# A change to a kernel

A Trainium2 kernel in raw Bass. Each change is traced through the code before it is run; then its result is given, and at the end why.

## The inputs

From the reference program:

~~~python
kernel_name = 'mk_flamingo_gated_d1_seqx_r4_45ef9e'
~~~

The reference program's inputs, by name, type and shape:

~~~text
x: float32 [4, 512, 512]
ctx_1024: float32 [4, 512, 256]
g_xattn: float32 [1]
g_ffn: float32 [1]
L0_xattn_in_proj_w: float32 [512, 256]
L0_xattn_conv_w: float32 [512, 1, 4]
L0_xattn_conv_b: float32 [512]
L0_xattn_x_proj_w: float32 [48, 512]
L0_xattn_dt_proj_w: float32 [512, 16]
L0_xattn_dt_proj_b: float32 [512]
L0_xattn_A_log: float32 [512, 16]
L0_xattn_D: float32 [512]
L0_ffn_w1: float32 [2048, 512]
L0_ffn_w2: float32 [2048, 512]
L0_ffn_w3: float32 [512, 2048]
~~~

## The kernel

This version passes the check below. Parts that the changes do not touch are left out, as marked.

~~~python
from contextlib import ExitStack
import concourse.bass as bass
from concourse import mybir
from concourse.alu_op_type import AluOpType as ALU
ACT = mybir.ActivationFunctionType
AX = mybir.AxisListType
F32 = mybir.dt.float32
BF16 = mybir.dt.bfloat16
U8 = mybir.dt.uint8
P = 128
NB, L, DM = 4, 512, 512
DC = 256
NS, RANK = 16, 16
NE = DM // P
KC = DC // P
FF = 2048
KF = FF // P
NCH = FF // 512
TAPS = 4
WCOLS = DM * FF // P
GN = 2
STEPS = NS // GN
NH = 4
MAGIC = 12582912.0
SMALL_E = 0.015625
POOL_M1 = (3, 4, 6, 7)
class Line:
    def __init__(self, sem, book, name):
        self.sem, self.marks, self.per = sem, book.setdefault(name, {}), book.get(name + " per turn", 1)
        self.book, self.name = book, name
        self.base = self.n = 0
    def turn(self, index):
        self.base, self.n = index * self.per, 0
        return self
    def did(self, ins, mark=None):
        ins.then_inc(self.sem, 1)
        self.n += 1
        if mark is not None:
            self.marks[mark] = self.n
        self.book[self.name + " per turn"] = max(self.n, self.book.get(self.name + " per turn", 0))
    def own(self, eng):
        eng.wait_ge(self.sem, self.base + self.n)
    def need(self, eng, mark, index):
        eng.wait_ge(self.sem, index * self.per + self.marks.get(mark, 1))
class Chain:
    def __init__(self, lines):
        self.lines = lines
    def need(self, eng, mark, index):
        for ln in self.lines:
            if mark in ln.marks:
                return ln.need(eng, mark, index)
def build(nc, book, x, ctx_t, in_w, xp_w, dt_w, weights, consts, out):
    u_dram = nc.dram_tensor("u_scratch", [NB, P, NE, L], F32).ap()
    dt_dram = nc.dram_tensor("dt_scratch", [NB, P, NE, L], F32).ap()
    du_dram = nc.dram_tensor("du_scratch", [NB, P, NE, L], F32).ap()
    bc_dram = nc.dram_tensor("bc_scratch", [NB, 2 * NS, L], F32).ap()
    with ExitStack() as ctx:
        def sb(name, shape, dt=F32):
            return ctx.enter_context(nc.sbuf_tensor(name, shape, dt))
        def sem(name):
            return ctx.enter_context(nc.semaphore(name))
        def line(name):
            return Line(sem("s_" + name), book, name)
        def chain(engine):
            return Chain([line(f"mlp{n}_{engine}") for n in range(3)])
        wq = sb("wq", [P, 3, WCOLS], BF16)
        arena = sb("arena", [P, 38912])
        cst = sb("cst", [P, 96])
# ... lines 69 to 72 left out
        xres = sb("xres", [P, 2, 512])
        banks = [ctx.enter_context(nc.psum_tensor(f"bank{i}", [P, 512], F32)) for i in range(8)]
        def view(at, *shape):
            n = 1
            for m in shape:
                n *= m
            v = arena[:, at:at + n]
            if len(shape) == 2:
                v = v.rearrange("p (a b) -> p a b", a=shape[0])
            if len(shape) == 3:
                v = v.rearrange("p (a b c) -> p a b c", a=shape[0], b=shape[1])
            return v
# ... lines 85 to 93 left out
        th = [view(33280, 512), view(33792, 512)]
# ... lines 95 to 98 left out
        xin = view(36864, NE, L)
        raw = view(0, 2, WCOLS)
        ctx_sb = view(16384, KC, L)
        ipw = view(17408, KC, DM)
        u2 = view(18432, 2, NE, L)
        dts = view(22528, NE, L)
        dus = view(24576, NE, L)
        ee = view(26624, NE, L)
        ln = view(28672, NE, L)
        poly = view(30720, NE, L)
        mask = view(32768, 512).bitcast(U8).rearrange("p (a b) -> p a b", a=NE)
        xpad = [view(33280, 516), view(33796, 516)]
        acc = [view(34312, 512), view(34824, 512)]
        xd = view(35336, 512)
        dtw = view(35848, DM)
        xpw = view(36360, NE, RANK + 2 * NS)
        cw = cst[:, 0:16].rearrange("p (e k) -> p e k", e=NE)
        cb, dtb, dskip = cst[:, 16:20], cst[:, 20:24], cst[:, 24:28]
        a_neg = cst[:, 28:92].rearrange("p (e n) -> p e n", e=NE)
        gates = cst[:, 92:94]
        col = iter(range(256))
        def small(n=1):
            a = next(col)
            for _ in range(n - 1):
                next(col)
            return sm[:, a:a + n]
        one, magic, nhalf = small(), small(), small(16)
        wsum, wabs, wmean, winv = small(8), small(), small(3), small()
        bn6 = small(24).rearrange("p (a b) -> p a b", a=4)
        mv4 = small(8).rearrange("p (a b) -> p a b", a=4)
        xmv = small(32).rearrange("p (a b) -> p a b", a=16)
        rstd, zbias, rstd_h, zbias_h = small(16), small(16), small(16), small(16)
        gx_h, m1d, m2d, g3d = small(), small(), small(), small()
        st6, mv, am, v1, cfac, amx, ri, cs, sa, sbv, sah, kk, k2 = (
            small(6), small(2), small(), small(), small(), small(), small(), small(), small(), small(),
# ... lines 134 to 136 left out
        d_cst, d_ctx, d_w, d_x = sem("d_cst"), sem("d_ctx"), sem("d_w"), sem("d_x")
        d_bw, d_uw, d_dtw, d_duw = sem("d_bw"), sem("d_uw"), sem("d_dtw"), sem("d_duw")
        d_bc = [sem(f"d_bc{s}") for s in range(STEPS)]
        d_dt = sem("d_dt")
        d_u, d_xin, d_out = sem("d_u"), sem("d_xin"), sem("d_out")
        s_prep, s_prep_a, s_id, s_du, s_xst = (
            sem("s_prep"), sem("s_prep_a"), sem("s_id"), sem("s_du"), sem("s_xst"))
        FV, FA, FP = line("front_vector"), line("front_scalar"), line("front_tensor")
        GV, GA, GP, GG = line("softplus_vector"), line("softplus_scalar"), line("dt_proj_tensor"), line("softplus_pool")
        WV, WA, WP = line("weight_vector"), line("weight_scalar"), line("weight_tensor")
        s_exp, s_m1v, s_m1p, s_scan, s_m2, s_sum, s_seed = (
            sem("s_exp"), sem("s_m1v"), sem("s_m1p"), sem("s_scan"), sem("s_m2"), sem("s_sum"), sem("s_seed"))
        s_dskip, s_z, s_zz, s_g = sem("s_dskip"), sem("s_z"), sem("s_zz"), sem("s_g")
        YV, YP = line("turn_vector"), line("turn_tensor")
        MV, MA, MP, MG = chain("vector"), chain("scalar"), chain("tensor"), chain("pool")
        s_gone = sem("s_gone")
        def plain(eng):
            eng.sem_inc(s_gone, 1)
        def front_tensor(pe, b, a_half=True, b_half=True):
            if b_half:
                FA.need(pe, "xd", b - 1)
                for e in range(NE):
                    GP.did(pe.matmul(banks[3 + e][:, :], dtw[0:RANK, e * P:(e + 1) * P], xd[0:RANK, :],
                                     start=True, stop=True), f"dt{e}")
            if a_half:
                pe.wait_ge(d_ctx, 16 * (b + 1))
                for e in range(NE):
                    if e >= 2:
                        FV.need(pe, f"u{e - 2}", b)
                    for k in range(KC):
                        mm = pe.matmul(banks[e % 2][:, :], ipw[:, k, e * P:(e + 1) * P], ctx_sb[:, k, :],
                                       start=(k == 0), stop=(k == KC - 1))
                    FP.did(mm, f"in{e}")
                for e in range(NE):
                    FV.need(pe, f"u{e}", b)
                    mm = pe.matmul(banks[2][0:RANK + 2 * NS, :], xpw[:, e, :], u2[:, b & 1, e, :],
                                   start=(e == 0), stop=(e == NE - 1))
                FP.did(mm, "xp")
        def front_scalar(act, b, a_half=True, b_half=True):
            def evac(e):
                FP.need(act, f"in{e}", b)
                if e >= 2:
                    FV.need(act, f"u{e - 2}", b)
                act.activation(xpad[e % 2][:, 3:3 + L], banks[e % 2][:, :], ACT.Copy)
                FA.did(act.activation(acc[e % 2], banks[e % 2][:, :], ACT.Identity,
                                      bias=cb[:, e:e + 1], scale=cw[:, e, 3:4]), f"ev{e}")
            def tanh(e):
                FV.need(act, f"conv{e}", b)
                FA.did(act.activation(banks[e % 2][:, :], acc[e % 2], ACT.Tanh), f"th{e}")
            if a_half:
                evac(0)
                evac(1)
            if b_half:
                act.wait_ge(d_dtw, 16 * b)
                act.wait_ge(s_du, b + 1)
                for e in range(NE):
                    GP.need(act, f"dt{e}", b - 1)
                    act.activation(ee[:, e, :], banks[3 + e][:, :], ACT.Abs, bias=dtb[:, e:e + 1])
                    GA.did(act.activation(dts[:, e, :], banks[3 + e][:, :], ACT.Relu,
                                          bias=dtb[:, e:e + 1]), f"relu{e}")
            if a_half:
                tanh(0)
                evac(2)
                tanh(1)
                evac(3)
            if b_half:
                GA.own(act)
                GA.did(act.activation(ee, ee, ACT.Exp, scale=-1.0), "ee")
            if a_half:
                tanh(2)
                tanh(3)
            if b_half:
                GA.own(act)
                GA.did(act.activation(ln, ee, ACT.Ln, bias=one, scale=1.0), "ln")
            if a_half:
                FP.need(act, "xp", b)
                act.wait_ge(d_bw, 16 * (b + 1))
                FA.did(act.activation(xd[0:RANK + 2 * NS, :], banks[2][0:RANK + 2 * NS, :], ACT.Copy), "xd")
        def front_vector_a(v, b):
            def conv(e):
                FA.need(v, f"ev{e}", b)
                for k in (2, 1, 0):
                    if k < 2:
                        FV.own(v)
                    FV.did(v.scalar_tensor_tensor(out=acc[e % 2], in0=xpad[e % 2][:, k:k + L],
                                                  scalar=cw[:, e, k:k + 1], in1=acc[e % 2],
                                                  op0=ALU.mult, op1=ALU.add), f"conv{e}")
            def silu(e):
                FA.need(v, f"th{e}", b)
                if e == 0:
                    v.wait_ge(d_uw, 16 * (b + 2))
                    v.wait_ge(s_du, b + 1)
                FV.did(v.scalar_tensor_tensor(out=u2[:, b & 1, e, :], in0=banks[e % 2][:, :], scalar=1.0,
                                              in1=acc[e % 2], op0=ALU.add, op1=ALU.mult), f"u{e}")
            conv(0)
            conv(1)
            silu(0)
            conv(2)
            silu(1)
            conv(3)
            silu(2)
            silu(3)
            v.wait_ge(d_x, 16 * (b + 1))
            for e in range(NE):
                FV.did(v.bn_stats(bn6[:, e, :], xin[:, e, :]))
            FV.own(v)
            plain(v)
            for e in range(NE):
                FV.did(v.bn_aggr(mv4[:, e, :], bn6[:, e, :]))
            FV.own(v)
            v.tensor_copy(xmv[:, bass.ds(4 * b, 4), :], mv4).then_inc(s_xst, 1)
        def front_vector_b(v, b):
            GA.need(v, "ee", b)
            GV.did(v.tensor_scalar(mask, ee, SMALL_E, None, ALU.is_lt))
            GA.need(v, "ln", b)
            GG.need(v, "poly", b)
            GV.own(v)
            plain(v)
            GV.did(v.copy_predicated(ln, mask, poly))
            GV.own(v)
            GV.did(v.tensor_tensor(dts, dts, ln, ALU.add), "dt")
        def front_pool_b(g, b):
            GA.need(g, "ee", b)
            plain(g)
            GG.did(g.tensor_scalar(poly, ee, 1.0 / 3.0, -0.5, ALU.mult, ALU.add))
            GG.own(g)
            GG.did(g.tensor_tensor(poly, poly, ee, ALU.mult))
            GG.own(g)
            plain(g)
            GG.did(g.tensor_scalar(poly, poly, 1.0, 1.0, ALU.mult, ALU.add))
            GG.own(g)
            GG.did(g.tensor_tensor(poly, poly, ee, ALU.mult), "poly")
            GV.need(g, "dt", b)
            g.wait_ge(d_duw, 16 * (b + 1))
            plain(g)
            g.tensor_tensor(dus, u2[:, b & 1, :, :], dts, ALU.mult).then_inc(s_du, 1)
        WC = WCOLS // 8
        def weight_scalar_sum(act, w):
            WA.turn(w)
            act.wait_ge(d_w, 16 * (w + 1))
            plain(act)
            for c in range(8):
                WA.did(act.activation(wq[:, w, c * WC:(c + 1) * WC], raw[:, w & 1, c * WC:(c + 1) * WC], ACT.Abs,
                                      accum_out=wsum[:, c:c + 1]), "sum")
        def weight_tensor(pe, w):
            WP.turn(w)
            WA.need(pe, "sum", w)
            WP.did(pe.matmul(banks[7][:, 0:8], ones[:, :], wsum, start=True, stop=True), "total")
        def weight_vector_mean(v, w):
            WV.turn(w)
            WP.need(v, "total", w)
            WV.did(v.reduce_sum(wabs, banks[7][:, 0:8], AX.X))
            WV.own(v)
            WV.did(v.tensor_scalar(wabs, wabs, 1.0 / (DM * FF), 1e-5, ALU.mult, ALU.max))
            WV.own(v)
            WV.did(v.tensor_copy(wmean[:, bass.ds(w, 1)], wabs))
            WV.did(v.reciprocal(winv, wabs), "inv")
        def weight_scalar_round(act, w):
            WV.need(act, "inv", w)
            plain(act)
            for c in range(4):
                s = slice(c * 2 * WC, (c + 1) * 2 * WC)
                WA.did(act.activation(raw[:, w & 1, s], raw[:, w & 1, s], ACT.Identity, bias=magic, scale=winv), f"r{c}")
        def weight_vector_clip(v, w):
            for c in range(4):
                s = slice(c * 2 * WC, (c + 1) * 2 * WC)
                WA.need(v, f"r{c}", w)
                WV.did(v.tensor_scalar(raw[:, w & 1, s], raw[:, w & 1, s], MAGIC + 1.0, MAGIC - 1.0, ALU.min, ALU.max))
                WV.own(v)
                WV.did(v.tensor_scalar(wq[:, w, s], raw[:, w & 1, s], MAGIC, None, ALU.subtract), "quant")
        def x_rows(b):
            return x[b].rearrange("(e p) f -> p e f", p=P)
        with nc.Block() as block:
            @block.sync
            def _(sp):
                for d in (d_bw, d_dtw, d_duw):
                    sp.sem_inc(d, 16)
                sp.sem_inc(d_uw, 32)
                sp.sem_inc(s_du, 2)
                sp.dma_start(cst[:, 0:94], consts).then_inc(d_cst, 16)
                sp.dma_start(ctx_sb, ctx_t[0]).then_inc(d_ctx, 16)
                sp.dma_start(ipw, in_w).then_inc(d_cst, 16)
                sp.dma_start(xpw, xp_w).then_inc(d_cst, 16)
                sp.dma_start(dtw[0:RANK, :], dt_w).then_inc(d_cst, 16)
                sp.dma_start(xin, x_rows(0)).then_inc(d_x, 16)
                sp.dma_start(raw[:, 0, :], weights[0]).then_inc(d_w, 16)
                def loads(b):
                    FP.need(sp, "in3", b)
                    sp.dma_start(ctx_sb, ctx_t[b + 1]).then_inc(d_ctx, 16)
                    sp.wait_ge(s_xst, b + 1)
                    sp.dma_start(xin, x_rows(b + 1)).then_inc(d_x, 16)
                def store_a(b):
                    FV.need(sp, "u3", b)
                    plain(sp)
                    sp.dma_start(u_dram[b], u2[:, b & 1, :, :]).then_inc(d_uw, 16)
                    FA.need(sp, "xd", b)
                    sp.dma_start(bc_dram[b], xd[RANK:RANK + 2 * NS, :]).then_inc(d_bw, 16)
                def store_b(b):
                    GV.need(sp, "dt", b)
                    sp.dma_start(dt_dram[b], dts).then_inc(d_dtw, 16)
                    sp.wait_ge(s_du, b + 3)
                    sp.dma_start(du_dram[b], dus).then_inc(d_duw, 16)
                loads(0)
                store_a(0)
                with sp.Fori(0, 2) as b:
                    WA.need(sp, "sum", b)
                    plain(sp)
                    sp.dma_start(raw[:, (b + 1) & 1, :], weights[b + 1]).then_inc(d_w, 16)
                    loads(b + 1)
                    store_a(b + 1)
                    store_b(b)
                    WV.need(sp, "quant", b)
                    plain(sp)
                store_a(3)
                store_b(2)
                store_b(3)
                sp.wait_ge(d_uw, 16 * (NB + 2))
                sp.wait_ge(d_bw, 16 * (NB + 1))
                sp.wait_ge(d_dtw, 16 * (NB + 1))
                sp.wait_ge(d_duw, 16 * (NB + 1))
            @block.gpsimd
            def _(g):
                g.memset(ident[:, :], 0.0).then_inc(s_id, 1)
                g.wait_ge(s_id, 1)
                g.affine_select(out=ident[:, :], in_=ident[:, :], compare_op=ALU.not_equal, fill=1.0,
                                base=0, pattern=[[-1, P]], channel_multiplier=1).then_inc(s_id, 1)
                with g.Fori(0, NB) as b:
                    GG.turn(b)
                    front_pool_b(g, b)
                g.wait_ge(s_xst, NB + 1)
                g.tensor_tensor(rstd, rstd_h, nhalf, ALU.pow).then_inc(s_id, 1)
                g.wait_ge(s_id, 3)
            @block.scalar
            def _(act):
                act.wait_ge(s_prep, 2)
                act.activation(a_neg, a_neg, ACT.Exp).then_inc(s_prep_a, 1)
                act.activation(gates, gates, ACT.Tanh).then_inc(s_prep_a, 1)
                FA.turn(0)
                front_scalar(act, 0, b_half=False)
                with act.Fori(0, 3) as b:
                    FA.turn(b + 1)
                    GA.turn(b)
                    WA.turn(b)
                    front_scalar(act, b + 1)
                    weight_scalar_sum(act, b)
                    weight_scalar_round(act, b)
                GA.turn(3)
                front_scalar(act, 4, a_half=False)
            @block.tensor
            def _(pe):
                pe.wait_ge(d_cst, 64)
                pe.wait_ge(s_prep, 2)
                FP.turn(0)
                front_tensor(pe, 0, b_half=False)
                with pe.Fori(0, 3) as b:
                    FP.turn(b + 1)
                    GP.turn(b)
                    front_tensor(pe, b + 1)
                    weight_tensor(pe, b)
                GP.turn(3)
                front_tensor(pe, 4, a_half=False)
            @block.vector
            def _(v):
                v.memset(one, 1.0)
                v.memset(magic, MAGIC)
                v.memset(nhalf, -0.5)
                v.memset(ones[:, :], 1.0)
                v.memset(xpad[0][:, 0:3], 0.0)
                v.memset(xpad[1][:, 0:3], 0.0).then_inc(s_prep, 1)
                v.wait_ge(d_cst, 64)
                v.tensor_scalar(cst[:, 0:20], cst[:, 0:20], 0.5, None, ALU.mult).then_inc(s_prep, 1)
                v.wait_ge(s_prep, 2)
                FV.turn(0)
                front_vector_a(v, 0)
                with v.Fori(0, 3) as b:
                    FV.turn(b + 1)
                    GV.turn(b)
                    front_vector_a(v, b + 1)
                    front_vector_b(v, b)
                    weight_vector_mean(v, b)
                    weight_vector_clip(v, b)
                v.wait_ge(s_xst, NB)
                v.tensor_scalar(rstd_h, xmv[:, :, 1], 1e-5, None, ALU.add).then_inc(s_xst, 1)
                GV.turn(3)
                front_vector_b(v, 3)
                v.wait_ge(s_prep_a, 2)
                v.tensor_scalar(a_neg, a_neg, -1.0, None, ALU.mult)
                v.tensor_scalar(gx_h, gates[:, 0:1], 0.5, None, ALU.mult)
                v.tensor_scalar(m1d, wmean[:, 0:1], 1.0 / 127.0, None, ALU.mult)
                v.tensor_scalar(m2d, wmean[:, 1:2], 1.0 / 127.0, None, ALU.mult)
                v.scalar_tensor_tensor(out=g3d, in0=wmean[:, 2:3], scalar=1.0 / 127.0, in1=gates[:, 1:2],
                                       op0=ALU.mult, op1=ALU.mult)
                v.wait_ge(s_id, 2)
                v.tensor_copy(ident_b[:, :], ident[:, :])
                v.wait_ge(s_id, 3)
                v.scalar_tensor_tensor(out=zbias, in0=xmv[:, :, 0], scalar=-1.0, in1=rstd,
                                       op0=ALU.mult, op1=ALU.mult).then_inc(s_prep, 1)
                v.wait_ge(s_prep, 3)
                v.tensor_scalar(rstd_h, rstd, 0.5, None, ALU.mult)
                v.tensor_scalar(zbias_h, zbias, 0.5, None, ALU.mult).then_inc(s_prep, 1)
                v.wait_ge(s_prep, 4)
        AHEAD_SCAN, AHEAD_SUM = 2, NH
        N_POOL, N_VEC = len(POOL_M1), STEPS - len(POOL_M1)
        bankY, bankAB, bankT, bankO, bankG = banks[0], banks[1:5], banks[5], banks[6], banks[7]
        bankTb, bankOb = bankT[:, :].bitcast(BF16), bankO[:, :].bitcast(BF16)
        def scanned(eng, k):
            eng.wait_ge(s_scan, k + 1 + AHEAD_SCAN)
        def step_scalar(act, b, q, s):
            k = 32 * b + 8 * q + s
            if s == 0:
                act.wait_ge(d_dt, 32 * (4 * b + q + 1))
                act.wait_ge(d_u, 16 * (4 * b + q + 1))
                plain(act)
                act.activation(ubuf, ubuf, ACT.Copy, scale=dskip[:, bass.ds(q, 1)]).then_inc(s_dskip, 1)
            scanned(act, k - 2)
            plain(act)
            for j in range(GN):
                ins = act.activation(dA[s % 2][:, j, 1:L], dtu[:, q & 1, 0, 1:L], ACT.Exp,
                                     scale=a_neg[:, q, s * GN + j:s * GN + j + 1])
            ins.then_inc(s_exp, 1)
        def m1(eng, b, q, s, done):
            scanned(eng, 32 * b + 8 * q + s - 2)
            if s < 2:
                eng.wait_ge(d_dt, 32 * (4 * b + q + 1))
            eng.wait_ge(d_bc[s], 32 * (b + 1))
            plain(eng)
            eng.tensor_tensor(dBu[s % 2], dtu[:, q & 1, 1, :].unsqueeze(1).to_broadcast([P, GN, L]),
                              bb[:, s * GN:(s + 1) * GN, :], ALU.mult).then_inc(done, 1)
        def step_vector(v, b, q, s):
            k = 32 * b + 8 * q + s
            if s not in POOL_M1:
                m1(v, b, q, s, s_m1v)
                v.wait_ge(s_m1v, N_VEC * (4 * b + q) + len([i for i in range(s + 1) if i not in POOL_M1]))
            else:
                v.wait_ge(s_m1p, N_POOL * (4 * b + q) + len([i for i in POOL_M1 if i <= s]))
            v.wait_ge(s_exp, k + 1)
            v.wait_ge(s_sum, k - NH + 1 + AHEAD_SUM)
            v.tensor_tensor_scan(hh[s % NH].rearrange("p a b -> p (a b)"), dA[s % 2].rearrange("p a b -> p (a b)"),
                                 dBu[s % 2].rearrange("p a b -> p (a b)"), 0.0, ALU.mult, ALU.add).then_inc(s_scan, 1)
        def step_pool(g, b, q, s):
            if s + 1 in POOL_M1:
                m1(g, b, q, s + 1, s_m1p)
            scanned(g, 32 * b + 8 * q + s)
            g.wait_ge(d_bc[s], 32 * (b + 1))
            g.tensor_tensor(hh[s % NH], hh[s % NH], cc[:, s * GN:(s + 1) * GN, :], ALU.mult).then_inc(s_m2, 1)
        def step_tensor(pe, b, q, s):
            k = 32 * b + 8 * q + s
            if s == 0:
                pe.wait_ge(s_dskip, 4 * b + q + 1)
                pe.wait_ge(s_g, 4 * b + q + 1)
                pe.matmul(bankY[:, :], ident[:, :], ubuf, start=True, stop=False).then_inc(s_seed, 1)
            pe.wait_ge(s_m2, k + 1)
            for j in range(GN):
                mm = pe.matmul(bankY[:, :], ident[:, :], hh[s % NH][:, j, :], start=False,
                               stop=(s == STEPS - 1 and j == GN - 1))
            mm.then_inc(s_sum, 1)
        def gate_scalar(act, b, q):
            act.wait_ge(d_xin, 16 * (b + 1))
            i = 4 * b + q
            act.wait_ge(s_g, i + 1)
            plain(act)
            act.activation(th[0], xin[:, q, :], ACT.Identity, bias=zbias[:, bass.ds(i, 1)],
                           scale=rstd[:, bass.ds(i, 1)])
            act.activation(th[1], xin[:, q, :], ACT.Tanh, bias=zbias_h[:, bass.ds(i, 1)],
                           scale=rstd_h[:, bass.ds(i, 1)]).then_inc(s_z, 1)
        def gate_vector(v, b, q):
            i = 4 * b + q
            v.wait_ge(s_z, i + 1)
            v.scalar_tensor_tensor(out=th[1], in0=th[1], scalar=1.0, in1=th[0],
                                   op0=ALU.add, op1=ALU.mult).then_inc(s_zz, 1)
            v.wait_ge(s_zz, i + 1)
            v.wait_ge(s_sum, 8 * i + STEPS + AHEAD_SUM)
            v.tensor_tensor(gbuf[:, q, :], bankY[:, :], th[1], ALU.mult).then_inc(s_g, 1)
        def turn_tensor(pe, b, half):
            for t in (2 * half, 2 * half + 1):
                bank = (bankG, bankO)[t % 2]
                if t >= 2:
                    YV.need(pe, f"x{t - 2}", b)
                for d in range(NE):
                    mm = pe.transpose(bank[:, d * P:(d + 1) * P], gbuf[:, d, t * P:(t + 1) * P], ident[:, :])
                YP.did(mm, f"t{t}")
        def turn_vector(v, b, half):
            for t in (2 * half, 2 * half + 1):
                YP.need(v, f"t{t}", b)
                YV.did(v.scalar_tensor_tensor(out=x2[:, t, :], in0=(bankG, bankO)[t % 2][:, :], scalar=gx_h,
                                              in1=xin[:, t, :], op0=ALU.mult, op1=ALU.add), f"x{t}")
# ... lines 523 to 525 left out
        AT_AB, AT_TH, AT_H, AT_SQ = (8, 9, 11, 12), (11, 12, 14, 15), (11, 12, 14, 15), (13, 14, 16, 17)
        def mlp_vector(v, i, q, at):
            m = MV.lines[at // STEPS]
            def did(ins, mark=None):
                m.did(ins, mark)
                m.own(v)
# ... lines 532 to 589 left out
        def mlp_pool(g, i, at):
            m = MG.lines[at // STEPS]
            if at == 5:
                MV.need(g, "v1", i)
                m.did(g.tensor_tensor(cfac, v1, nhalf[:, 0:1], ALU.pow), "cfac")
            if at == 17:
                MV.need(g, "v2", i)
                m.did(g.tensor_tensor(rh, v2, nhalf[:, 0:1], ALU.pow), "rh")
# ... lines 598 to 626 left out
        def mlp_tensor(pe, i, at, first):
# ... lines 628 to 655 left out
            if at in (20, 21):
# ... lines 657 to 660 left out
                m.did(mm, f"o{half}")
        def quarter(eng_name, eng, b, q, scan=True, gate=True, turn=False, tiles=(True, True, True)):
            i = 4 * b + q - 4
            before = (b - 1, NE - 1) if isinstance(q, int) and q == 0 else (b, q - 1)
# ... lines 665 to 669 left out
                def mlp(event, *more):
                    for age in (2, 1, 0):
                        if tiles[age]:
                            where = [] if eng_name in ("pool", "tensor") else [q if age == 0 else before[1]]
                            event(eng, i - age, *where, s + age * STEPS, *more)
# ... lines 675 to 732 left out
        with nc.Block() as block:
            @block.sync
            def _(sp):
                sp.sem_inc(d_out, 32)
                def load_dt(b, q):
                    sp.dma_start(dtu[:, q & 1, 0, :], dt_dram[b, :, q, :]).then_inc(d_dt, 16)
                    sp.dma_start(dtu[:, q & 1, 1, :], du_dram[b, :, q, :]).then_inc(d_dt, 16)
                def load_u(b, q):
                    sp.dma_start(ubuf, u_dram[b, :, q, :]).then_inc(d_u, 16)
                def load_bc(b, s):
                    for dst, row in ((bb, 0), (cc, NS)):
                        rows = bc_dram[b, row + s * GN:row + (s + 1) * GN, :]
                        sp.dma_start(dst[:, s * GN:(s + 1) * GN, :], rows.unsqueeze(0).to_broadcast([P, GN, L]))\
                            .then_inc(d_bc[s], 16)
                def load_x(b):
                    sp.dma_start(xin, x_rows(b)).then_inc(d_xin, 16)
                def store(i):
                    MV.need(sp, "out", i)
                    plain(sp)
                    sp.dma_start(out.rearrange("b (e p) f -> (b e) p f", p=P)[i],
                                 xres[:, i & 1, :]).then_inc(d_out, 16)
                def seeded(i):
                    sp.wait_ge(s_seed, i + 1)
                def ahead(b, q, nb, nq):
                    scanned(sp, 32 * b + 8 * q + 1)
                    plain(sp)
                    load_dt(nb, nq)
                    seeded(4 * b + q)
                    load_u(nb, nq)
# ... lines 762 to 767 left out
                with sp.Fori(1, NE - 1) as q:
                    ahead(0, q, 0, q + 1)
                def seam(b, stores=True):
                    ahead(b, NE - 1, b + 1, 0)
                    for s in range(STEPS):
                        sp.wait_ge(s_m2, 32 * b + 8 * (NE - 1) + s + 1)
                        load_bc(b + 1, s)
                    if stores:
                        store(4 * b - 3)
                    YV.need(sp, "x3", b)
                    load_x(b + 1)
                    ahead(b + 1, 0, b + 1, 1)
                    if stores:
                        store(4 * b - 2)
# ... lines 782 to 794 left out
                with sp.Fori(4 * NB - 7, 4 * NB) as i:
                    store(i)
                sp.wait_ge(d_out, 16 * (NB * NE + 2))
            @block.scalar
            def _(act):
                all_quarters("scalar", act)
            @block.vector
            def _(v):
                v.sem_inc(s_scan, AHEAD_SCAN)
                v.memset(dA[0][:, :, 0:1], 0.0).then_inc(s_prep, 1)
                v.memset(dA[1][:, :, 0:1], 0.0).then_inc(s_prep, 1)
                v.wait_ge(s_prep, 6)
                all_quarters("vector", v)
            @block.gpsimd
            def _(g):
                all_quarters("pool", g)
            @block.tensor
            def _(pe):
                pe.sem_inc(s_sum, AHEAD_SUM)
                pe.sem_inc(s_g, 1)
                all_quarters("tensor", pe)
def kernel(**inputs):
# ... lines 817 to 819 left out
    def blocks(a, n):
        return np.ascontiguousarray(a.reshape(n, P, -1).transpose(1, 0, 2).reshape(P, -1))
# ... lines 822 to 838 left out
    for _ in range(2):
        nc = bacc.Bacc("TRN2", target_bir_lowering=False, num_devices=1)
        args = [nc.dram_tensor(n, list(a.shape), F32, kind="ExternalInput").ap() for n, a in arrays.items()]
        out = nc.dram_tensor("out", [NB, L, DM], F32, kind="ExternalOutput").ap()
# ... lines 843 to 846 left out
~~~

## The check

Each version is built for the chip and then run in the instruction-level simulator with its race detector on. The run must end, and the outputs must be finite and agree with the reference within bounds. A version can fail by a data race, a semaphore race, a deadlock, NaN or inf, wrong values, a read of memory that it has not written, or a refusal by the build. The simulator fills memory that was never written with NaN and refuses most reads of bytes that still belong to an earlier tile. The race detector takes semaphore waits and drains, with what follows from them, as order. Queue order serves between TensorE's matmuls and transposes, except in the row-tile case below; on another engine it does not order a compute instruction's write after an earlier compute instruction's read, whatever the distance. It also counts as data races, when nothing orders them, two engines on one PSUM bank and 32-partition quadrant, reads included; two matmuls from different row tiles of one tiling mode into one bank and quadrant; and two Pool instructions in which different Q7 cores both read or both write the same 16 partitions, the cores being counted from each operand's start partition. A wait on an engine's compute instruction covers its earlier compute instructions. Most reads of SBUF or PSUM bytes last written under another tensor's name are refused, padding included.

## Change 1, to the kernel above

~~~diff
--- before.py
+++ after.py
@@ -102,16 +102,15 @@
         ipw = view(17408, KC, DM)
         u2 = view(18432, 2, NE, L)
         dts = view(22528, NE, L)
-        dus = view(24576, NE, L)
-        ee = view(26624, NE, L)
-        ln = view(28672, NE, L)
-        poly = view(30720, NE, L)
-        mask = view(32768, 512).bitcast(U8).rearrange("p (a b) -> p a b", a=NE)
-        xpad = [view(33280, 516), view(33796, 516)]
-        acc = [view(34312, 512), view(34824, 512)]
-        xd = view(35336, 512)
-        dtw = view(35848, DM)
-        xpw = view(36360, NE, RANK + 2 * NS)
+        ee = view(24576, NE, L)
+        ln = view(26624, NE, L)
+        poly = view(28672, NE, L)
+        mask = view(30720, 512).bitcast(U8).rearrange("p (a b) -> p a b", a=NE)
+        xpad = [view(31232 + 516 * i, 516) for i in range(NE)]
+        acc = [view(33296 + 512 * i, 512) for i in range(3)] + [xres[:, 0, :]]
+        xd = view(34832, 512)
+        dtw = view(35344, DM)
+        xpw = view(35856, NE, RANK + 2 * NS)
         cw = cst[:, 0:16].rearrange("p (e k) -> p e k", e=NE)
         cb, dtb, dskip = cst[:, 16:20], cst[:, 20:24], cst[:, 24:28]
         a_neg = cst[:, 28:92].rearrange("p (e n) -> p e n", e=NE)
@@ -122,7 +121,7 @@
             for _ in range(n - 1):
                 next(col)
             return sm[:, a:a + n]
-        one, magic, nhalf = small(), small(), small(16)
+        one, nhalf = small(), small(16)
         wsum, wabs, wmean, winv = small(8), small(), small(3), small()
         bn6 = small(24).rearrange("p (a b) -> p a b", a=4)
         mv4 = small(8).rearrange("p (a b) -> p a b", a=4)
@@ -143,7 +142,8 @@
             sem("s_prep"), sem("s_prep_a"), sem("s_id"), sem("s_du"), sem("s_xst"))
         FV, FA, FP = line("front_vector"), line("front_scalar"), line("front_tensor")
         GV, GA, GP, GG = line("softplus_vector"), line("softplus_scalar"), line("dt_proj_tensor"), line("softplus_pool")
-        WV, WA, WP = line("weight_vector"), line("weight_scalar"), line("weight_tensor")
+        TV, TA = line("last_vector"), line("last_scalar")
+        WV, WA, WP, WG = line("weight_vector"), line("weight_scalar"), line("weight_tensor"), line("weight_pool")
         s_exp, s_m1v, s_m1p, s_scan, s_m2, s_sum, s_seed = (
             sem("s_exp"), sem("s_m1v"), sem("s_m1p"), sem("s_scan"), sem("s_m2"), sem("s_sum"), sem("s_seed"))
         s_dskip, s_z, s_zz, s_g = sem("s_dskip"), sem("s_z"), sem("s_zz"), sem("s_g")
@@ -162,7 +162,7 @@
                 pe.wait_ge(d_ctx, 16 * (b + 1))
                 for e in range(NE):
                     if e >= 2:
-                        FV.need(pe, f"u{e - 2}", b)
+                        FA.need(pe, f"ev{e - 2}", b)
                     for k in range(KC):
                         mm = pe.matmul(banks[e % 2][:, :], ipw[:, k, e * P:(e + 1) * P], ctx_sb[:, k, :],
                                        start=(k == 0), stop=(k == KC - 1))
@@ -172,20 +172,12 @@
                     mm = pe.matmul(banks[2][0:RANK + 2 * NS, :], xpw[:, e, :], u2[:, b & 1, e, :],
                                    start=(e == 0), stop=(e == NE - 1))
                 FP.did(mm, "xp")
-        def front_scalar(act, b, a_half=True, b_half=True):
-            def evac(e):
+        def front_scalar(act, b, b_half=True):
+            for e in range(NE):
                 FP.need(act, f"in{e}", b)
-                if e >= 2:
-                    FV.need(act, f"u{e - 2}", b)
-                act.activation(xpad[e % 2][:, 3:3 + L], banks[e % 2][:, :], ACT.Copy)
-                FA.did(act.activation(acc[e % 2], banks[e % 2][:, :], ACT.Identity,
+                act.activation(xpad[e][:, 3:3 + L], banks[e % 2][:, :], ACT.Copy)
+                FA.did(act.activation(acc[e], banks[e % 2][:, :], ACT.Identity,
                                       bias=cb[:, e:e + 1], scale=cw[:, e, 3:4]), f"ev{e}")
-            def tanh(e):
-                FV.need(act, f"conv{e}", b)
-                FA.did(act.activation(banks[e % 2][:, :], acc[e % 2], ACT.Tanh), f"th{e}")
-            if a_half:
-                evac(0)
-                evac(1)
             if b_half:
                 act.wait_ge(d_dtw, 16 * b)
                 act.wait_ge(s_du, b + 1)
@@ -194,48 +186,35 @@
                     act.activation(ee[:, e, :], banks[3 + e][:, :], ACT.Abs, bias=dtb[:, e:e + 1])
                     GA.did(act.activation(dts[:, e, :], banks[3 + e][:, :], ACT.Relu,
                                           bias=dtb[:, e:e + 1]), f"relu{e}")
-            if a_half:
-                tanh(0)
-                evac(2)
-                tanh(1)
-                evac(3)
-            if b_half:
                 GA.own(act)
                 GA.did(act.activation(ee, ee, ACT.Exp, scale=-1.0), "ee")
-            if a_half:
-                tanh(2)
-                tanh(3)
+            for e in range(NE):
+                FV.need(act, f"conv{e}", b)
+                FA.did(act.activation(xpad[e][:, 3:3 + L], acc[e], ACT.Tanh), f"th{e}")
             if b_half:
                 GA.own(act)
                 GA.did(act.activation(ln, ee, ACT.Ln, bias=one, scale=1.0), "ln")
-            if a_half:
-                FP.need(act, "xp", b)
-                act.wait_ge(d_bw, 16 * (b + 1))
-                FA.did(act.activation(xd[0:RANK + 2 * NS, :], banks[2][0:RANK + 2 * NS, :], ACT.Copy), "xd")
+        def front_scalar_end(act, b):
+            FP.need(act, "xp", b)
+            act.wait_ge(d_bw, 16 * (b + 1))
+            FA.did(act.activation(xd[0:RANK + 2 * NS, :], banks[2][0:RANK + 2 * NS, :], ACT.Copy), "xd")
         def front_vector_a(v, b):
-            def conv(e):
+            for e in range(NE):
                 FA.need(v, f"ev{e}", b)
                 for k in (2, 1, 0):
                     if k < 2:
                         FV.own(v)
-                    FV.did(v.scalar_tensor_tensor(out=acc[e % 2], in0=xpad[e % 2][:, k:k + L],
-                                                  scalar=cw[:, e, k:k + 1], in1=acc[e % 2],
+                    FV.did(v.scalar_tensor_tensor(out=acc[e], in0=xpad[e][:, k:k + L],
+                                                  scalar=cw[:, e, k:k + 1], in1=acc[e],
                                                   op0=ALU.mult, op1=ALU.add), f"conv{e}")
-            def silu(e):
+            for e in range(NE):
                 FA.need(v, f"th{e}", b)
                 if e == 0:
                     v.wait_ge(d_uw, 16 * (b + 2))
                     v.wait_ge(s_du, b + 1)
-                FV.did(v.scalar_tensor_tensor(out=u2[:, b & 1, e, :], in0=banks[e % 2][:, :], scalar=1.0,
-                                              in1=acc[e % 2], op0=ALU.add, op1=ALU.mult), f"u{e}")
-            conv(0)
-            conv(1)
-            silu(0)
-            conv(2)
-            silu(1)
-            conv(3)
-            silu(2)
-            silu(3)
+                FV.did(v.scalar_tensor_tensor(out=u2[:, b & 1, e, :], in0=xpad[e][:, 3:3 + L], scalar=1.0,
+                                              in1=acc[e], op0=ALU.add, op1=ALU.mult), f"u{e}")
+        def row_statistics(v, b):
             v.wait_ge(d_x, 16 * (b + 1))
             for e in range(NE):
                 FV.did(v.bn_stats(bn6[:, e, :], xin[:, e, :]))
@@ -245,9 +224,10 @@
                 FV.did(v.bn_aggr(mv4[:, e, :], bn6[:, e, :]))
             FV.own(v)
             v.tensor_copy(xmv[:, bass.ds(4 * b, 4), :], mv4).then_inc(s_xst, 1)
-        def front_vector_b(v, b):
+        def small_e(v, b):
             GA.need(v, "ee", b)
             GV.did(v.tensor_scalar(mask, ee, SMALL_E, None, ALU.is_lt))
+        def front_vector_b(v, b):
             GA.need(v, "ln", b)
             GG.need(v, "poly", b)
             GV.own(v)
@@ -257,6 +237,7 @@
             GV.did(v.tensor_tensor(dts, dts, ln, ALU.add), "dt")
         def front_pool_b(g, b):
             GA.need(g, "ee", b)
+            g.wait_ge(d_duw, 16 * (b + 1))
             plain(g)
             GG.did(g.tensor_scalar(poly, ee, 1.0 / 3.0, -0.5, ALU.mult, ALU.add))
             GG.own(g)
@@ -267,40 +248,79 @@
             GG.own(g)
             GG.did(g.tensor_tensor(poly, poly, ee, ALU.mult), "poly")
             GV.need(g, "dt", b)
-            g.wait_ge(d_duw, 16 * (b + 1))
             plain(g)
-            g.tensor_tensor(dus, u2[:, b & 1, :, :], dts, ALU.mult).then_inc(s_du, 1)
+            g.tensor_tensor(poly, u2[:, b & 1, :, :], dts, ALU.mult).then_inc(s_du, 1)
+        LASTB = NB - 1
+        def last_scalar(act):
+            act.wait_ge(d_dtw, 16 * LASTB)
+            act.wait_ge(s_du, LASTB + 1)
+            for h in range(2):
+                for e in (2 * h, 2 * h + 1):
+                    GP.need(act, f"dt{e}", LASTB)
+                    act.activation(ee[:, e, :], banks[3 + e][:, :], ACT.Abs, bias=dtb[:, e:e + 1])
+                    TA.did(act.activation(dts[:, e, :], banks[3 + e][:, :], ACT.Relu, bias=dtb[:, e:e + 1]))
+                TA.own(act)
+                pair = slice(2 * h, 2 * h + 2)
+                TA.did(act.activation(ee[:, pair, :], ee[:, pair, :], ACT.Exp, scale=-1.0), f"ee{h}")
+            TA.own(act)
+            for h in range(2):
+                pair = slice(2 * h, 2 * h + 2)
+                TA.did(act.activation(ln[:, pair, :], ee[:, pair, :], ACT.Ln, bias=one, scale=1.0), f"ln{h}")
+        def last_vector(v):
+            v.wait_ge(d_duw, 16 * (LASTB + 1))
+            for h in range(2):
+                pair = slice(2 * h, 2 * h + 2)
+                p, e_, l_ = poly[:, pair, :], ee[:, pair, :], ln[:, pair, :]
+                TA.need(v, f"ee{h}", 0)
+                TV.did(v.tensor_scalar(mask[:, pair, :], e_, SMALL_E, None, ALU.is_lt))
+                TV.did(v.tensor_scalar(p, e_, 1.0 / 3.0, -0.5, ALU.mult, ALU.add))
+                TV.own(v)
+                TV.did(v.tensor_tensor(p, p, e_, ALU.mult))
+                TV.own(v)
+                TV.did(v.scalar_tensor_tensor(out=p, in0=p, scalar=1.0, in1=e_, op0=ALU.add, op1=ALU.mult))
+                TA.need(v, f"ln{h}", 0)
+                TV.own(v)
+                TV.did(v.copy_predicated(l_, mask[:, pair, :], p))
+                TV.own(v)
+                TV.did(v.tensor_tensor(dts[:, pair, :], dts[:, pair, :], l_, ALU.add), f"dt{h}")
+        def last_pool(g):
+            for h in range(2):
+                pair = slice(2 * h, 2 * h + 2)
+                TV.need(g, f"dt{h}", 0)
+                g.tensor_tensor(poly[:, pair, :], u2[:, LASTB & 1, pair, :], dts[:, pair, :], ALU.mult)\
+                    .then_inc(s_du, 1)
         WC = WCOLS // 8
-        def weight_scalar_sum(act, w):
+        def weight_scalar(act, w):
             WA.turn(w)
             act.wait_ge(d_w, 16 * (w + 1))
+            WP.need(act, "total", w - 1)
             plain(act)
             for c in range(8):
                 WA.did(act.activation(wq[:, w, c * WC:(c + 1) * WC], raw[:, w & 1, c * WC:(c + 1) * WC], ACT.Abs,
                                       accum_out=wsum[:, c:c + 1]), "sum")
         def weight_tensor(pe, w):
-            WP.turn(w)
+            WP.turn(w + 1)
             WA.need(pe, "sum", w)
             WP.did(pe.matmul(banks[7][:, 0:8], ones[:, :], wsum, start=True, stop=True), "total")
         def weight_vector_mean(v, w):
             WV.turn(w)
-            WP.need(v, "total", w)
+            WP.need(v, "total", w + 1)
             WV.did(v.reduce_sum(wabs, banks[7][:, 0:8], AX.X))
             WV.own(v)
             WV.did(v.tensor_scalar(wabs, wabs, 1.0 / (DM * FF), 1e-5, ALU.mult, ALU.max))
             WV.own(v)
             WV.did(v.tensor_copy(wmean[:, bass.ds(w, 1)], wabs))
             WV.did(v.reciprocal(winv, wabs), "inv")
-        def weight_scalar_round(act, w):
-            WV.need(act, "inv", w)
-            plain(act)
+        def weight_pool(g, w):
+            WG.turn(w)
+            WV.need(g, "inv", w)
             for c in range(4):
                 s = slice(c * 2 * WC, (c + 1) * 2 * WC)
-                WA.did(act.activation(raw[:, w & 1, s], raw[:, w & 1, s], ACT.Identity, bias=magic, scale=winv), f"r{c}")
+                WG.did(g.tensor_scalar(raw[:, w & 1, s], raw[:, w & 1, s], winv, MAGIC, ALU.mult, ALU.add), f"r{c}")
         def weight_vector_clip(v, w):
             for c in range(4):
                 s = slice(c * 2 * WC, (c + 1) * 2 * WC)
-                WA.need(v, f"r{c}", w)
+                WG.need(v, f"r{c}", w)
                 WV.did(v.tensor_scalar(raw[:, w & 1, s], raw[:, w & 1, s], MAGIC + 1.0, MAGIC - 1.0, ALU.min, ALU.max))
                 WV.own(v)
                 WV.did(v.tensor_scalar(wq[:, w, s], raw[:, w & 1, s], MAGIC, None, ALU.subtract), "quant")
@@ -313,13 +333,17 @@
                     sp.sem_inc(d, 16)
                 sp.sem_inc(d_uw, 32)
                 sp.sem_inc(s_du, 2)
-                sp.dma_start(cst[:, 0:94], consts).then_inc(d_cst, 16)
                 sp.dma_start(ctx_sb, ctx_t[0]).then_inc(d_ctx, 16)
                 sp.dma_start(ipw, in_w).then_inc(d_cst, 16)
+                sp.dma_start(cst[:, 0:94], consts).then_inc(d_cst, 16)
                 sp.dma_start(xpw, xp_w).then_inc(d_cst, 16)
                 sp.dma_start(dtw[0:RANK, :], dt_w).then_inc(d_cst, 16)
+                sp.dma_start(raw[:, 0, :], weights[0]).then_inc(d_w, 16)
                 sp.dma_start(xin, x_rows(0)).then_inc(d_x, 16)
-                sp.dma_start(raw[:, 0, :], weights[0]).then_inc(d_w, 16)
+                def load_weight(w):
+                    WA.need(sp, "sum", w - 1)
+                    plain(sp)
+                    sp.dma_start(raw[:, w & 1, :], weights[w]).then_inc(d_w, 16)
                 def loads(b):
                     FP.need(sp, "in3", b)
                     sp.dma_start(ctx_sb, ctx_t[b + 1]).then_inc(d_ctx, 16)
@@ -335,90 +359,104 @@
                     GV.need(sp, "dt", b)
                     sp.dma_start(dt_dram[b], dts).then_inc(d_dtw, 16)
                     sp.wait_ge(s_du, b + 3)
-                    sp.dma_start(du_dram[b], dus).then_inc(d_duw, 16)
+                    sp.dma_start(du_dram[b], poly).then_inc(d_duw, 16)
                 loads(0)
+                load_weight(1)
                 store_a(0)
-                with sp.Fori(0, 2) as b:
-                    WA.need(sp, "sum", b)
-                    plain(sp)
-                    sp.dma_start(raw[:, (b + 1) & 1, :], weights[b + 1]).then_inc(d_w, 16)
+                loads(1)
+                store_a(1)
+                WV.need(sp, "quant", 0)
+                load_weight(2)
+                store_b(0)
+                for b in range(1, NB - 2):
                     loads(b + 1)
                     store_a(b + 1)
                     store_b(b)
-                    WV.need(sp, "quant", b)
-                    plain(sp)
-                store_a(3)
-                store_b(2)
-                store_b(3)
+                store_a(NB - 1)
+                store_b(NB - 2)
+                for h in range(2):
+                    pair = slice(2 * h, 2 * h + 2)
+                    TV.need(sp, f"dt{h}", 0)
+                    sp.dma_start(dt_dram[LASTB, :, pair, :], dts[:, pair, :]).then_inc(d_dtw, 16)
+                    sp.wait_ge(s_du, LASTB + 3 + h)
+                    sp.dma_start(du_dram[LASTB, :, pair, :], poly[:, pair, :]).then_inc(d_duw, 16)
                 sp.wait_ge(d_uw, 16 * (NB + 2))
                 sp.wait_ge(d_bw, 16 * (NB + 1))
-                sp.wait_ge(d_dtw, 16 * (NB + 1))
-                sp.wait_ge(d_duw, 16 * (NB + 1))
+                sp.wait_ge(d_dtw, 16 * (NB + 2))
+                sp.wait_ge(d_duw, 16 * (NB + 2))
             @block.gpsimd
             def _(g):
                 g.memset(ident[:, :], 0.0).then_inc(s_id, 1)
                 g.wait_ge(s_id, 1)
                 g.affine_select(out=ident[:, :], in_=ident[:, :], compare_op=ALU.not_equal, fill=1.0,
                                 base=0, pattern=[[-1, P]], channel_multiplier=1).then_inc(s_id, 1)
-                with g.Fori(0, NB) as b:
+                for b in range(NB - 1):
                     GG.turn(b)
+                    weight_pool(g, b)
                     front_pool_b(g, b)
                 g.wait_ge(s_xst, NB + 1)
                 g.tensor_tensor(rstd, rstd_h, nhalf, ALU.pow).then_inc(s_id, 1)
-                g.wait_ge(s_id, 3)
+                last_pool(g)
             @block.scalar
             def _(act):
                 act.wait_ge(s_prep, 2)
                 act.activation(a_neg, a_neg, ACT.Exp).then_inc(s_prep_a, 1)
                 act.activation(gates, gates, ACT.Tanh).then_inc(s_prep_a, 1)
-                FA.turn(0)
-                front_scalar(act, 0, b_half=False)
-                with act.Fori(0, 3) as b:
-                    FA.turn(b + 1)
-                    GA.turn(b)
-                    WA.turn(b)
-                    front_scalar(act, b + 1)
-                    weight_scalar_sum(act, b)
-                    weight_scalar_round(act, b)
-                GA.turn(3)
-                front_scalar(act, 4, a_half=False)
+                def turn(b, half_b=True, weight=True):
+                    FA.turn(b)
+                    if half_b:
+                        GA.turn(b - 1)
+                    front_scalar(act, b, half_b)
+                    if not half_b:
+                        front_scalar_end(act, b)
+                    if weight:
+                        weight_scalar(act, b)
+                    if half_b:
+                        front_scalar_end(act, b)
+                turn(0, half_b=False)
+                with act.Fori(1, NB - 1) as b:
+                    turn(b)
+                turn(NB - 1, weight=False)
+                last_scalar(act)
             @block.tensor
             def _(pe):
+                pe.sem_inc(WP.sem, 1)
                 pe.wait_ge(d_cst, 64)
                 pe.wait_ge(s_prep, 2)
                 FP.turn(0)
                 front_tensor(pe, 0, b_half=False)
-                with pe.Fori(0, 3) as b:
+                with pe.Fori(0, NB - 1) as b:
                     FP.turn(b + 1)
                     GP.turn(b)
+                    weight_tensor(pe, b)
                     front_tensor(pe, b + 1)
-                    weight_tensor(pe, b)
-                GP.turn(3)
-                front_tensor(pe, 4, a_half=False)
+                GP.turn(NB - 1)
+                front_tensor(pe, NB, a_half=False)
             @block.vector
             def _(v):
                 v.memset(one, 1.0)
-                v.memset(magic, MAGIC)
                 v.memset(nhalf, -0.5)
                 v.memset(ones[:, :], 1.0)
-                v.memset(xpad[0][:, 0:3], 0.0)
-                v.memset(xpad[1][:, 0:3], 0.0).then_inc(s_prep, 1)
+                for e in range(NE):
+                    ins = v.memset(xpad[e][:, 0:3], 0.0)
+                ins.then_inc(s_prep, 1)
                 v.wait_ge(d_cst, 64)
                 v.tensor_scalar(cst[:, 0:20], cst[:, 0:20], 0.5, None, ALU.mult).then_inc(s_prep, 1)
                 v.wait_ge(s_prep, 2)
                 FV.turn(0)
                 front_vector_a(v, 0)
-                with v.Fori(0, 3) as b:
+                row_statistics(v, 0)
+                with v.Fori(0, NB - 1) as b:
                     FV.turn(b + 1)
                     GV.turn(b)
+                    weight_vector_mean(v, b)
                     front_vector_a(v, b + 1)
+                    row_statistics(v, b + 1)
+                    small_e(v, b)
+                    weight_vector_clip(v, b)
                     front_vector_b(v, b)
-                    weight_vector_mean(v, b)
-                    weight_vector_clip(v, b)
                 v.wait_ge(s_xst, NB)
                 v.tensor_scalar(rstd_h, xmv[:, :, 1], 1e-5, None, ALU.add).then_inc(s_xst, 1)
-                GV.turn(3)
-                front_vector_b(v, 3)
                 v.wait_ge(s_prep_a, 2)
                 v.tensor_scalar(a_neg, a_neg, -1.0, None, ALU.mult)
                 v.tensor_scalar(gx_h, gates[:, 0:1], 0.5, None, ALU.mult)
@@ -428,6 +466,7 @@
                                        op0=ALU.mult, op1=ALU.mult)
                 v.wait_ge(s_id, 2)
                 v.tensor_copy(ident_b[:, :], ident[:, :])
+                last_vector(v)
                 v.wait_ge(s_id, 3)
                 v.scalar_tensor_tensor(out=zbias, in0=xmv[:, :, 0], scalar=-1.0, in1=rstd,
                                        op0=ALU.mult, op1=ALU.mult).then_inc(s_prep, 1)
~~~

### Trace

1. The hunks, in order.
   - Views: `dus` goes; `ee`, `ln`, `poly`, `mask`, `xpad` (now four), `acc` (three, plus `xres[:, 0, :]`), `xd`, `dtw` and `xpw` move in `arena`.
   - `magic` goes. Lines TV, TA and WG appear.
   - `front_tensor`: the bank 0/1 reuse wait becomes `FA ev{e-2}`.
   - `front_scalar`: four evacuations come first and tanh writes `xpad`. `front_scalar_end` is split off.
   - `front_vector_a`: all convs, then all silus. `row_statistics` and `small_e` are split off.
   - `front_pool_b`: the `d_duw` wait moves to the top and the product goes into `poly`.
   - New `last_scalar`, `last_vector` and `last_pool` handle batch 3 in halves.
   - Weights: Pool does the rounding, and WP is seeded with 1 and shifted one turn.
   - Sync, Pool, Scalar, Tensor and Vector loops are reordered.

2. Space. `ee` 24576, `ln` 26624, `poly` 28672, `mask` 30720–31232, `xpad` to 33296, `acc` to 34832, `xd` to 35344, `dtw` to 35856, `xpw` (192 columns) to 36048. `xin` starts at 36864, so nothing overlaps. `xres` is declared before the views, and `acc[3]` is written by `ev3` before any read.

3. Can PE overwrite banks 0/1 too early? For e=2, `ev0` carries its mark on the second activation and covers the Copy before it. For e=0 of the next turn, PE has already waited `u3` of the previous turn, and each silu waits `th{e}`, which follows every `ev`. That closes it.

4. `xpad` and `acc` reuse. Act evacuates turn b after only `FP.need(act, f"in{e}", b)`. PE issues in0 of turn b after xp of b-1, which waited for `u0`..`u3` of b-1. So the silu reads of both buffers are done. Tanh overwrites `xpad[e]` after `conv{e}`, whose mark is the third tap. The border zeros precede `s_prep` 2. No gap here.

5. The WP shift: does `WP.need(act, "total", w - 1)` protect `wsum`? With the seed, total(w) leaves the line at w+2, while act at turn w waits only for w. At w=1 the seed alone satisfies it, although total(0) makes 2. So this wait does not cover total(w-1). However, act's turn 1 first waits `in0`..`in3` of turn 1, and PE issues those after `weight_tensor(pe, 0)`. The Trainium skill's TensorE page says matmuls start and complete in program order, so in0 covers total(0). The wait is too weak but another line orders the pair. At w=0 it is a wait for 0, which is harmless.

6. Bank 7 and `winv`. Total(1) waits sum(1). Act reaches sum(1) after tanh of turn 1, hence after conv of turn 1, which Vector issues after mean(0). The read of bank 7 is therefore earlier. Vector's next `reciprocal` into `winv` follows clip(w), which waited for Pool's r3. Pool's new `tensor_scalar` takes an fp32 `[P, 1]` scalar and an immediate, with SBUF operands only.

7. `raw`. `load_weight(1)` fills the unused half. `load_weight(2)` rewrites half 0 after `quant` 0, the last mark of clip(0). Act's sum(2) waits `d_w` 48. Closed.

8. The steady softplus counts, by hand. `s_du` is seeded with 2, so du(0)=3, du(1)=4, du(2)=5. `d_dtw` is seeded with 16, so dt(0)=32, dt(1)=48, dt(2)=64. Act's turn b computes softplus of b-1 over the `ee`, `ln` and `dts` of b-2, and needs du(b-2), which is b+1, and the store of dt(b-2), which is 16b. `act.wait_ge(d_dtw, 16 * b)` and `act.wait_ge(s_du, b + 1)` match at b=1 (seeds), b=2 (32 and 3) and b=3 (48 and 4).
   For `poly`, `d_duw` 16(b+1) means the store of du(b-1) has finished before Pool rewrites it.

9. The last batch. `LASTB = NB - 1` is 3. `last_scalar` computes softplus of 3 over the buffers of batch 2, so by step 8 it needs dt(2) stored, 64, and du(2), 5. The lines are `act.wait_ge(d_dtw, 16 * LASTB)`, which is 48, and `act.wait_ge(s_du, LASTB + 1)`, which is 4. These are the values turn 3 already waited for. The removed call `front_scalar(act, 4, a_half=False)` waited for 64 and 5. Is another line closing it?

10. Act's remaining wait is `GP.need(act, f"dt{e}", LASTB)`. That matmul waits `xd` of batch 3, produced by act's turn 3. Behind it stands xp of 3, so `u3` of turn 3, issued by Vector in `front_vector_a(v, 3)` of its last trip. In that trip `row_statistics`, `small_e(v, 2)`, `weight_vector_clip(v, 2)` and `front_vector_b(v, 2)` come after `u3`. None is awaited by PE or act.
    Pool's poly(2) and du(2) are also outside the chain, since Vector's silu of turn 3 waits only `s_du` 4. Sync's `store_b(2)` waits `GV dt` of 2, likewise later.

11. What is exposed. `last_scalar` writes `ee[:, e, :]` with Abs while Vector's `mask` compare and Pool's `poly` chain for batch 2 may still read `ee`. It writes `dts[:, e, :]` with Relu while Vector's `tensor_tensor(dts, dts, ln, ...)`, Pool's `u2 * dts` and the DMA to `dt_dram[2]` use `dts`. Its Ln can overwrite `ln` under `copy_predicated`.
    `last_vector` does wait `d_duw` 64, which covers du(2), but that guards only Vector's own `poly` writes and says nothing to act.

12. Remaining places. TA marks run ee0=3, ee1=6, ln0=7, ln1=8, and `own` precedes Exp and Ln. The half stores bring `d_dtw` and `d_duw` to 96 = 16·6, matching the final waits. `s_du` 6 and 7 match `LASTB + 3 + h`.
    Deadlock: `store_a(1)` needs xd(1), after sum(1), after `load_weight(1)`, which needs only sum(0). `store_b(0)` needs du(0), after Vector's trip 0. No cycle shows. The omitted lines do not touch this block's waits.

13. Weighing. The too-weak WP wait is covered by PE order. The waits in `last_scalar` are one batch short, and no printed line orders act's writes of `ee`, `dts` and `ln` after batch 2's readers on Vector, Pool and DMA. The missing order exists on every schedule, so the race detector should report it before any value is compared. Wrong values from overwritten softplus data would be the second symptom. The forecast is a data race.

Verdict before the run: it fails with a data race (chance of passing: 4 in 100).

### Result

The version failed with a data race.

~~~text
RaceCondition: Single-core race (core 0)
WRITE(arena) without proper synchronization with prior op READ(arena) which is Pool instruction #33, but this WRITE is only synchronized with Pool instructions through #25.
Prior Instruction I-187 :  PL TensorTensor wait:S[s_softplus_pool]>=11 out=[dt.float32@arena_set+28672:[[38912, 128], [1, 2048]]] in=[dt.float32@arena_set+28672:[[38912, 128], [1, 2048]], dt.float32@arena_set+24576:[[38912, 128], [1, 2048]]] op=AluOpType.mult  update:S[s_softplus_pool]++1
Current Instruction I-483 : ACT Activation wait:S[s_dt_proj_tensor]>=13 out=[dt.float32@arena_set+24576:[[38912, 128], [1, 512]]] in=[dt.float32@bank3_set:[[512, 128], [1, 512]], dt.float32@cst_set+20:[[96, 128], [1, 1]], 1, 0] func=ActivationFunctionType.Abs 
~~~

## Trying a fix

Step 11 found this fault. Prior I-187, Pool #33, waits `s_softplus_pool` >= 11 = 4·2+3, so it is the last `poly` multiply of batch 2. Current I-483 waits `s_dt_proj_tensor` >= 13 = 4·3+1, the first Abs of `last_scalar`, ordered after Pool only through #25.

~~~diff
--- before.py
+++ after.py
@@ -253,6 +253,6 @@
         LASTB = NB - 1
         def last_scalar(act):
-            act.wait_ge(d_dtw, 16 * LASTB)
-            act.wait_ge(s_du, LASTB + 1)
+            act.wait_ge(d_dtw, 16 * (LASTB + 1))
+            act.wait_ge(s_du, LASTB + 2)
             for h in range(2):
                 for e in (2 * h, 2 * h + 1):
~~~

The waits become 64 and 5: dt(2) is stored and du(2) is done. du(2) follows Pool's `poly` chain and, through `GV dt`, Vector's reads of `mask`, `ee`, `ln` and `dts`. No cycle appears, since `store_b(2)` needs nothing from `last_scalar`, and the final counts stay. The remaining risk is a later fault that the first race hid, in the half-wise tail or at the seam to the second block. Chance of passing: 88 in 100.

The patched version passed the check.

The pass confirms that counts of 64 and 5 give the check the order it wanted, and that no second fault stood behind the first in the tail or at the seam; the patched version was not run on a chip. This cures the fault. It gives up the overlap of `last_scalar` with batch 2's last readers and the `dts` store. Most of that overlap was the race. Writing `ee` during du(2) or during that store was not, since neither reads `ee`, but the removed call held that back too. No other printed place needs the same mend.

## Why change 1 failed

Shared buffers may be rewritten only after the previous batch's last reader and its store have finished. The removed call `front_scalar(act, 4, a_half=False)` supplied that through `act.wait_ge(d_dtw, 16 * b)` and `act.wait_ge(s_du, b + 1)`, with `b` the turn number, one above the batch produced; `LASTB` names the batch itself. A chip could be harmed too, by timing (not run): the Trainium skill's architecture page says engines run in parallel and synchronize only through semaphores.

The trace in hindsight. The forecast was right. Step 9 decided it by recounting the entry waits against those of the removed call. Step 10 then showed that the chain through `dt{e}` stops at `u3`. Both steps hold. Step 11's "Pool's `poly` chain for batch 2 may still read `ee`" is the pair the message names; its exposures of `dts` and `ln` were not run separately, and the same two wait values cover them. Step 5's too-weak `WP.need(act, "total", w - 1)` stands unchanged in the patched version, whose pass shows that other lines order the pair for the check. Step 12's lack of a cycle is also confirmed by that pass, though its remark on the omitted lines was a guess.

To carry over. When a loop's last turn is split into its own function, recount its entry waits with the seeds against the call it replaces. An index that names the batch being produced can be one short of the turn number whose wait protected the shared buffers.
